# A change to a kernel

A Trainium2 kernel in Tile for eight cores. Each change is traced through the code before it is run; then its result is given, and at the end why.

## The inputs

From the reference program:

~~~python
kernel_name = 'mk_seq_preln_d1_jaxref_r4_5cbb7b'
_drawn_inputs = setup_float32
def setup_float32(seed: int=0):
    np.random.seed(seed)
    _w = jnp.asarray
    def _L0_attn_setup():
        import jax, jax.numpy as jnp
        import numpy as np
        B, S, E = (2, 1024, 256)
        H = 16
        W = 64
        def _chunk3(x):
            prev = jnp.pad(x[:, :-1], ((0, 0), (1, 0), (0, 0), (0, 0), (0, 0)))
            nxt = jnp.pad(x[:, 1:], ((0, 0), (0, 1), (0, 0), (0, 0), (0, 0)))
            return jnp.stack([prev, x, nxt], axis=-1)
        key = jax.random.key(0)
        ks = jax.random.split(key, 4)
        hs = jax.random.normal(ks[0], (B, S, E), jnp.float32)
        def lin(k):
            kw, kb = jax.random.split(k)
            return (jax.random.normal(kw, (E, E), jnp.float32) * 0.02, jax.random.normal(kb, (E,), jnp.float32) * 0.02)
        Wq, bq = lin(ks[1])
        Wk, bk = lin(ks[2])
        Wv, bv = lin(ks[3])
        return {'hidden_states': hs, 'Wq': Wq, 'bq': bq, 'Wk': Wk, 'bk': bk, 'Wv': Wv, 'bv': bv}
    _L0_attn_in = _L0_attn_setup()
    def _L0_ffn_setup():
        import jax, jax.numpy as jnp
        import numpy as np
        D = 256
        H = 1024
        E = 8
        TOPK = 2
        CAP_F = 1.25
        key = jax.random.key(0)
        ks = jax.random.split(key, 6)
        sc = 0.02
        return {'x': jax.random.normal(ks[0], (4, 512, D), jnp.float32), 'Wg': jax.random.normal(ks[1], (D, E), jnp.float32) * sc, 'bg': jnp.zeros((E,), jnp.float32), 'W1': jax.random.normal(ks[2], (E, D, H), jnp.float32) * sc, 'W2': jax.random.normal(ks[3], (E, D, H), jnp.float32) * sc, 'W3': jax.random.normal(ks[4], (E, H, D), jnp.float32) * sc}
    _L0_ffn_in = _L0_ffn_setup()
    _d = {'L0_attn_hidden_states': _L0_attn_in['hidden_states'], 'L0_attn_Wq': _L0_attn_in['Wq'], 'L0_attn_bq': _L0_attn_in['bq'], 'L0_attn_Wk': _L0_attn_in['Wk'], 'L0_attn_bk': _L0_attn_in['bk'], 'L0_attn_Wv': _L0_attn_in['Wv'], 'L0_attn_bv': _L0_attn_in['bv'], 'L0_ffn_Wg': _L0_ffn_in['Wg'], 'L0_ffn_bg': _L0_ffn_in['bg'], 'L0_ffn_W1': _L0_ffn_in['W1'], 'L0_ffn_W2': _L0_ffn_in['W2'], 'L0_ffn_W3': _L0_ffn_in['W3']}
    _x0 = _d['L0_attn_hidden_states']
    _d['L0_attn_hidden_states'] = jax.random.normal(jax.random.fold_in(jax.random.key(0), 1), (32, 512, 256), dtype=_x0.dtype)
    del _x0
    return _d
def setup_float32(seed=0):
    import zlib
    import numpy as np
    out = dict(_drawn_inputs(seed))
    spreads = {'L0_ffn_bg': (0.0, 0.749)}
    factors = {'L0_attn_Wq': 8.0,
     'L0_attn_bq': 8.0,
     'L0_attn_Wk': 8.0,
     'L0_attn_bk': 200.0,
     'L0_attn_bv': 2.787,
     'L0_ffn_Wg': 3.457,
     'L0_ffn_W1': 3.033,
     'L0_ffn_W2': 3.0,
     'L0_ffn_W3': 2.999}
    for name, (base, spread) in spreads.items():
        noise = np.random.default_rng([zlib.crc32(name.encode()), seed]).standard_normal(out[name].shape)
        drawn = base * np.exp(spread * noise) if base else spread * noise
        out[name] = jnp.asarray(drawn.astype(out[name].dtype))
    for name, factor in factors.items():
        out[name] = (out[name] * factor).astype(out[name].dtype)
    return out
def setup_inputs():
    return {k: jnp.asarray(v).astype(jnp.bfloat16) for k, v in setup_float32(0).items()}
~~~

## The kernel

This version passes the check below. Parts that the changes do not touch are left out, as marked.

~~~python
from contextlib import ExitStack
from itertools import chain
import concourse.bass as bass
import concourse.tile as tile
from concourse import mybir
from concourse.libnrt import PhysicalAddress, logical_to_physical_core_id
from concourse.masks import make_identity
from concourse.replica_groups import get_dma_mask_from_physical
from concourse.kernels.custom_comms.mesh import (
    tile_mesh_alltoall_device,
)
BF = mybir.dt.bfloat16
F16 = mybir.dt.float16
F32 = mybir.dt.float32
I32 = mybir.dt.int32
U32 = mybir.dt.uint32
ALU = mybir.AluOpType
ACTF = mybir.ActivationFunctionType
AX = mybir.AxisListType
NSTEP = 4
NE = 8
CAP = 2560
EPS = 1e-5
NT = 3
NPASS = 18 - NT
ROWS = (1024, 1536, 2048)
EARLY = 256
FLOORS = {1: 0, 2: 1}
VS = 4096
RW = 1216
FIELDS = {"x": (0, 256), "cnt": (1024, 9), "hot": (1060, 16), "wt": (1124, 2), "pos": (1132, 8), "tot": (1164, 9),
          "ms": (1200, 4)}
BIG = 65536.0
DEN_LO = 1e-20
DEN_HI = 1e30
REDO = 32
GROUPS = [list(range(8))]
def input_shard_spec():
    return {}
def bc(ap, shape):
    return ap.to_broadcast(shape)
def fld(buf, name):
    at, n = FIELDS[name]
    return buf[:, at:at + 4 * n].rearrange("p (t f) -> p t f", t=4)
class K:
    def __init__(self, tc, ins, outs):
        self.tc = tc
        self.nc = tc.nc
        self.ins = ins
        self.out = outs[0]
    def consts(self, pool, psum):
        nc, ins = self.nc, self.ins
        self.ident = pool.tile([128, 128], F16, name="ident")
        make_identity(nc, self.ident[:])
        self.identb = identb = pool.tile([128, 128], BF, name="identb")
        make_identity(nc, identb[:])
        wT = []
        for i, nm in enumerate(["Wq", "Wk", "Wv"]):
            w = pool.tile([128, 2, 256], BF, name="wld", bufs=3)
            nc.scalar.dma_start(w[:], ins["L0_attn_" + nm][:, :].rearrange("(t p) d -> p t d", p=128))
            ps = psum.tile([128, 2, 256], BF, name="tp", tag="tp")
# ... lines 62 to 66 left out
            o = pool.tile([128, 2, 256], BF, name="wT" + nm)
# ... lines 68 to 73 left out
        ones = pool.tile([128, 128], F16, name="ones")
        nc.vector.memset(ones[:], 1.0)
        self.ones = ones
        self.c128 = pool.tile([128, 128], F16, name="c128")
        nc.vector.memset(self.c128[:], 1.0 / 128)
        p0 = pool.tile([128, 1], F32, name="p0")
        self.p0 = p0
        self.pi = pi = pool.tile([128, 1], I32, name="pi")
        nc.gpsimd.iota(pi[:], [[0, 1]], base=0, channel_multiplier=1)
        pb = pool.tile([128, 1], I32, name="pb")
        nc.vector.tensor_single_scalar(pb[:], pi[:], 15, ALU.bitwise_and)
        nc.vector.tensor_single_scalar(p0[:], pb[:], 0.0, ALU.is_equal)
        po = pool.tile([128, 1], I32, name="po")
        nc.vector.tensor_single_scalar(po[:], pi[:], 16, ALU.bitwise_and)
        modd = pool.tile([128, 1], F32, name="modd")
        nc.vector.tensor_single_scalar(modd[:], po[:], 0.0, ALU.not_equal)
        meven = pool.tile([128, 1], F32, name="meven")
        nc.vector.tensor_single_scalar(meven[:], po[:], 0.0, ALU.is_equal)
        self.modd, self.meven = modd, meven
        self.iota8 = pool.tile([128, 8], U32, name="iota8")
        nc.gpsimd.iota(self.iota8[:], [[1, 8]], base=0, channel_multiplier=0)
        nc.vector.tensor_single_scalar(self.base_loc[:], self.iota8[:], float(VS), ALU.mult)
        self.mhalf = pool.tile([128, 4], F32, name="mhalf")
        nc.gpsimd.memset(self.mhalf[:], -0.5)
        bq16 = pool.tile([128, 2], BF, name="bq16")
# ... lines 99 to 101 left out
        self.bq = pool.tile([128, 2], F32, name="bq")
        nc.vector.tensor_single_scalar(self.bq[:], bq16[:], 0.25, ALU.mult)
        bk16 = pool.tile([128, 2], BF, name="bk16")
# ... lines 105 to 107 left out
        self.bv = pool.tile([128, 256], BF, name="bv")
        nc.scalar.dma_start(self.bv[:], ins["L0_attn_bv"][:].unsqueeze(0).to_broadcast([128, 256]))
        self.bg = pool.tile([128, 8], BF, name="bg")
        nc.scalar.dma_start(self.bg[:], ins["L0_ffn_bg"][:].unsqueeze(0).to_broadcast([128, 8]))
        self.Wg = pool.tile([128, 2, 8], BF, name="Wg")
        nc.scalar.dma_start(self.Wg[:], ins["L0_ffn_Wg"][:, :].rearrange("(k p) e -> p k e", p=128))
        bk32 = pool.tile([128, 2], F32, name="bk32")
        nc.vector.tensor_single_scalar(bk32[:], bk16[:], -1.0, ALU.mult)
        hm = pool.tile([128, 8], F32, name="hm")
        nc.gpsimd.memset(hm[:], 1.0)
        hm2 = pool.tile([128, 8], F32, name="hm2")
        nc.gpsimd.affine_select(hm2[:], hm[:], [[-16, 8]], ALU.is_ge, 0.0, base=0, channel_multiplier=1)
        hm3 = pool.tile([128, 8], F32, name="hm3")
        nc.gpsimd.affine_select(hm3[:], hm2[:], [[16, 8]], ALU.is_ge, 0.0, base=15, channel_multiplier=-1)
        self.BKn = pool.tile([128, 2, 8], F16, name="BKn")
        for g in range(2):
            nc.vector.tensor_scalar(self.BKn[:, g, :], hm3[:], bk32[:, g:g + 1], None, ALU.mult)
        def mask(name, pattern, base, cm, op):
            m = pool.tile([128, 128], F16, name=name)
            nc.gpsimd.affine_select(m[:], ones[:], pattern, op, 0.0, base=base, channel_multiplier=cm)
            return m
# ... lines 129 to 132 left out
        self.cnt = pool.tile([128, 2], I32, name="cnt")
        nc.gpsimd.iota(self.cnt[:, 0:1], [[0, 1]], base=0, channel_multiplier=1)
        nc.gpsimd.iota(self.cnt[:, 1:2], [[0, 1]], base=127, channel_multiplier=-1)
        self.i128 = pool.tile([128, 128], I32, name="i128")
        nc.gpsimd.iota(self.i128[:], [[1, 128]], base=0, channel_multiplier=0)
        ih = pool.tile([128, 8, 3], I32, name="ih")
        nc.gpsimd.iota(ih[:], [[VS // 128, 8], [1, 3]], base=0, channel_multiplier=0)
        self.hlist = pool.tile([128, 24], F16, name="hlist")
        self.hlist0 = pool.tile([128, 24], F16, name="hlist0")
        nc.gpsimd.tensor_copy(self.hlist0[:], ih[:].rearrange("p a b -> p (a b)"))
        nc.gpsimd.tensor_copy(self.hlist[:], ih[:].rearrange("p a b -> p (a b)"))
        self.ni = pool.tile([128, 16], I32, name="ni")
        nc.gpsimd.iota(self.ni[:], [[512, 4], [16, 4]], base=0, channel_multiplier=1)
        it = pool.tile([128, NPASS], I32, name="it")
        nc.gpsimd.iota(it[:], [[1, NPASS]], base=NT, channel_multiplier=0)
        self.itile = pool.tile([128, NPASS], F32, name="itile")
        nc.gpsimd.tensor_copy(self.itile[:], it[:])
    def late_consts(self):
        nc, pool, pi, p0 = self.nc, self.cst, self.pi, self.p0
        self.npad = cf = pool.tile([128, 2], F32, name="cf")
        nc.vector.tensor_copy(cf[:], self.cnt[:])
        self.haspad = ge1 = pool.tile([128, 2], F32, name="ge1")
        nc.vector.tensor_single_scalar(ge1[:], cf[:], 63.5, ALU.is_lt)
        z1 = pool.tile([128, 2], F32, name="z1")
# ... lines 157 to 162 left out
        self.m_all0 = pool.tile([128, 128], F16, name="m_all0")
        nc.vector.tensor_scalar(self.m_all0[:], self.ones[:], p0[:], None, ALU.mult)
        yield
        self.m_pre = pool.tile([128, 128], F16, name="m_pre")
        nc.vector.tensor_scalar(self.m_pre[:], self.m_lt[:], p0[:], None, ALU.mult)
        yield
        self.floor = pool.tile([128, 2, 8], F32, name="floor")
# ... lines 170 to 172 left out
        self.iota128 = pool.tile([128, 128], F16, name="iota128")
        nc.vector.tensor_copy(self.iota128[:], self.i128[:])
        yield
        p48 = pool.tile([128, 1], I32, name="p48")
        nc.vector.tensor_single_scalar(p48[:], pi[:], 4, ALU.arith_shift_right)
        p48f = pool.tile([128, 1], F32, name="p48f")
# ... lines 179 to 181 left out
        self.nidx = pool.tile([128, 16], F32, name="nidx")
        nc.vector.tensor_scalar(self.nidx[:], self.ni[:], p48f[:], None, ALU.add)
        yield
        self.trash = pool.tile([128, 1], F32, name="trash")
        nc.vector.tensor_single_scalar(self.trash[:], pi[:], -128.0, ALU.add)
    def load_weights(self, pool, es):
        nc, ins = self.nc, self.ins
        for e in es:
            w1 = pool.tile([128, 2, 1024], BF, name=f"W1_{e}", bufs=1)
            nc.sync.dma_start(w1[:], ins["L0_ffn_W1"][e].rearrange("(k p) h -> p k h", p=128))
            w2 = pool.tile([128, 2, 1024], BF, name=f"W2_{e}", bufs=1)
            nc.sync.dma_start(w2[:], ins["L0_ffn_W2"][e].rearrange("(k p) h -> p k h", p=128))
            w3 = pool.tile([128, 8, 256], BF, name=f"W3_{e}", bufs=1)
            nc.sync.dma_start(w3[:], ins["L0_ffn_W3"][e].rearrange("(k p) d -> p k d", p=128))
            self.W1.append(w1)
            self.W2.append(w2)
            self.W3.append(w3)
    def rstd(self, pool, mv, tag):
        nc = self.nc
        ve = pool.tile([128, 4], F32, name="ve", tag=tag + "ve")
        nc.vector.tensor_single_scalar(ve[:], mv[:, :, 1], EPS, ALU.add)
        r = pool.tile([128, 4], F32, name="rs", tag=tag + "rs")
        nc.gpsimd.tensor_tensor(r[:], ve[:], self.mhalf[:], ALU.pow)
        nb = pool.tile([128, 4], F32, name="nb", tag=tag + "nb")
        nc.gpsimd.tensor_tensor(nb[:], mv[:, :, 0], r[:], ALU.mult)
        nc.gpsimd.tensor_scalar(nb[:], nb[:], -1.0, None, ALU.mult)
        return ve, r, nb
    def load_x(self, j):
        nc = self.nc
        x = self.ins["L0_attn_hidden_states"]
        xt = self.apool.tile([128, 4, 256], BF, name=f"xt{j}", bufs=1)
        nc.sync.dma_start(
            xt[:], x[bass.ds(self.pid + 8 * j, 1), :, :].rearrange("b (t p) d -> p (b t) d", p=128)
        )
        self.xt.append(xt)
    def init_vb(self, g):
        memset, Vb = self.nc.gpsimd.memset, self.Vb[g]
        memset(Vb[0:64, :, :, 17:34], 0.0)
        memset(Vb[64:128, :, :, 0:17], 0.0)
        memset(Vb[0:64, :, :, 16:17], 1.0)
        memset(Vb[64:128, :, :, 33:34], 1.0)
    def init_p(self, g):
        self.nc.gpsimd.memset(self.P[g][:, :, :, 0:64], 0.0)
        self.nc.gpsimd.memset(self.P[g][:, :, :, 448:512], 0.0)
    def norm1(self, j):
        nc, pool = self.nc, self.apool
        xt = self.xt[j]
        st = pool.tile([128, 4, 6], F32, name="st")
        mv = pool.tile([128, 4, 2], F32, name="mv")
# ... lines 231 to 238 left out
        _, rs, nb = self.rstd(pool, mv, "a")
        xh = pool.tile([128, 4, 256], F16, name=f"xh{j % 3}", bufs=1)
# ... lines 241 to 252 left out
    def front(self, j, safe=False):
        nc, pool = self.nc, self.apool
        xt, xh = self.xt[j], self.xh[j]
        xT = pool.tile([128, 2, 576], F16, name="xT", bufs=1)
        QT = pool.tile([128, 2, 512], F16, name="QT")
        Kb = pool.tile([128, 2, 8, 2, 64], F16, name="Kb")
# ... lines 259 to 268 left out
        for g in range(2):
            for W in (self.WqT, self.WkT):
                ps = self.pp.tile([128, 512], F32, name="pj", tag="pj")
# ... lines 272 to 278 left out
                else:
                    Kr = pool.tile([128, 512], F16, name="Kr")
# ... lines 281 to 286 left out
        for w in range(4):
            sh = w // 2
            ps = self.pp.tile([128, 2, 256], F32, name="pj", tag="pj")
# ... lines 290 to 309 left out
        ps = self.pp.tile([128, 2, 16], F32, name="pj", tag="pj")
# ... lines 311 to 320 left out
    def scores(self, j, g, k):
        nc = self.nc
        xt, QT, Kb, Vb, pad = self.fr[j]
        P = self.P[g]
        lo = 128 if k == 0 else 64
        hi = 384 if k == 3 else 448
        tiles = [self.psS.tile([128, 2, 512], F32, name=f"S{h}", tag=f"S{h}") for h in range(2)]
# ... lines 328 to 344 left out
    def pv(self, j, g, m):
        nc, pool = self.nc, self.apool
        xt, QT, Kb, Vb, pad = self.fr[j]
        P = self.P[g]
        if g == 0 and m == 0:
            self.at.append(pool.tile([128, 4, 256], F32, name="at"))
            self.dn.append(pool.tile([128, 64], F32, name="dn"))
        po = self.po.tile([128, 136], F32, name="po", tag="po")
# ... lines 353 to 363 left out
    def finish_pv(self):
        if self.evac is None:
            return
        nc, pool = self.nc, self.apool
        j, g, m, po = self.evac
        self.evac = None
        at, dn, pad = self.at[j], self.dn[j], self.fr[j][4]
        pov = po[:].rearrange("p (h d) -> p h d", d=17)
        rec = dn[:, (m * 2 + g) * 8:(m * 2 + g + 1) * 8]
        if m in (0, 3):
            den = pool.tile([128, 8], F32, name="den")
            nc.vector.scalar_tensor_tensor(
                den[:], pad[:, m // 3, g * 8:(g + 1) * 8], self.npad[:, m // 3:m // 3 + 1], pov[:, :, 16],
                ALU.mult, ALU.add,
            )
            yield 1
            nc.vector.reciprocal(rec, den[:])
        else:
            nc.vector.reciprocal(rec, pov[:, :, 16])
        yield 1
        nc.vector.tensor_tensor(
            at[:, m, g * 128:(g + 1) * 128].rearrange("p (h d) -> p h d", d=16),
            pov[:, :, 0:16],
            rec.unsqueeze(2).to_broadcast([128, 8, 16]),
            ALU.mult,
        )
    def attention(self):
        nc, E = self.nc, mybir.EngineType
        with self.tc.manual_schedule(engines={E.PE, E.Activation, E.DVE, E.Pool}):
# ... lines 393 to 404 left out
            next(norms)
            def run(gens):
                more, busy = set(), list(gens)
                while busy:
                    turn, busy = busy, []
                    for p in turn:
                        r = next(p, 0)
                        if r == 1:
                            busy.append(p)
                        elif r is None:
                            more.add(p)
                return [p for p in gens if p in more]
            def step(others, posts):
                if i < 8 * NSTEP or self.idx[0] is not None:
                    return run(others + posts)
                first = run(others + posts[:1])
                return run(first) + posts[1:]
            live = [self.ffn_units()]
            while i < 8 * NSTEP + 4:
                if i == 0:
                    self.init_p(1)
                if i == 4:
                    self.init_vb(1)
                    fronts.append(self.late_consts())
                if i % 8 == 3 and i < 8 * NSTEP - 8:
                    fronts.append(self.front(i // 8 + 1))
                if i % 8 == 1 and 8 < i < 8 * NSTEP + 4:
                    posts.append(self.post(i // 8 - 1))
                both = step([self.finish_pv()] + fronts, posts)
                fronts, posts = [p for p in both if p in fronts], [p for p in both if p in posts]
                if i < 4:
                    fronts = run(run(fronts))
                if i < 8 * NSTEP:
                    j, r = divmod(i, 8)
                    self.scores(j, r // 4, r % 4)
                if 4 <= i < 8 * NSTEP + 4:
                    j, r = divmod(i - 4, 8)
                    self.pv(j, r // 4, r % 4)
                both = step(fronts, posts)
                fronts, posts = [p for p in both if p in fronts], [p for p in both if p in posts]
                if i < 2 or i % 2 == 0:
                    next(norms, None)
                if i == 8 * NSTEP:
                    junk = self.apool.tile([128, 1], F32, name="junk1", bufs=1)
                    nc.scalar.activation(junk[:], self.p0[:], ACTF.Silu)
                if i == 8 * NSTEP + 1:
                    self.load_last()
                if i >= 8 * NSTEP:
                    self.pump()
                i += 1
            run([self.finish_pv()])
            while posts or live:
                posts, live = step([], posts), run(live)
                self.pump()
                if not posts and self.over is None:
                    posts, self.over = [self.overflow(self.apool, self.po, "po")], 0
    def load_last(self):
        nc, ins, e = self.nc, self.ins, NE - 1
        w = self.ap1.tile([128, 3, 2048], BF, name="w7", tag="P0")
        views = []
        for i, (nm, k) in enumerate((("W1", 2), ("W2", 2), ("W3", 8))):
            v = w[:, i, :].rearrange("p (k h) -> p k h", k=k)
            nc.sync.dma_start(v, ins["L0_ffn_" + nm][e].rearrange("(k p) h -> p k h", p=128))
            views.append(v)
        for lst, v in zip((self.W1, self.W2, self.W3), views):
            lst.append(v)
    def pump(self):
        c = len(self.sent)
        self.tick += 1
        if c == NT * NE or self.idx[c // NE] is None or (c >= 12 and self.taken < 4 * (c // 4 - 2)):
            return
        if c % 4 == 0:
            t = f"xh{(1 + c // 4) % 3}"
            self.xr.append(self.apool.tile([128, 4, 256], F16, name="xr" + t, tag=t, bufs=1))
        ph, e = divmod(c, NE)
        self.nc.gpsimd.indirect_dma_start(
            self.xr[c // 4][:, c % 4, :], None, self.xin[ph][:, :],
            bass.IndirectOffsetOnAxis(ap=self.idx[ph][0][:, e:e + 1], axis=0),
        )
        self.sent.append(self.tick)
    def ffn_units(self):
# ... lines 486 to 488 left out
        ys = [pool.tile([128, 4, 256], BF, name="y4", tag="xT", bufs=1)]
        def place(c):
            if c == 2 * NE:
                ys.append(pool.tile([128, 4, 256], BF, name="y4b", tag="x2T", bufs=1))
            return ys[c // 4 % len(ys)][:, c % 4, :]
        def T(c):
            ps = self.pp.tile([128, 2, 128], F16, name="ftp0", tag="pj")
            for k in range(2):
                nc.tensor.transpose(ps[:, k, :], self.xr[c // 4][:, c % 4, k * 128:(k + 1) * 128], self.ident[:])
            self.taken = c + 1
            yield
            XT[c] = pool.tile([128, 2, 128], F16, name="XT0", tag="Kr")
            nc.scalar.copy(XT[c][:], ps[:])
        def A(c, u):
            if u == 0:
                hs[c] = pool.tile([128, 8, 128], BF, name="h0", tag="Kb")
            ps = self.psS.tile([128, 2, 4, 128], F32, name=f"ab{u}", tag=f"S{u}")
# ... lines 506 to 513 left out
            sl = pool.tile([128, 4, 128], F32, name="sl0", tag="QT")
# ... lines 515 to 517 left out
        def W(c):
            ph, e = divmod(c, NE)
            _, didx, inf = self.idx[ph]
            py = self.pp.tile([128, 256], F32, name="py0", tag="pj")
# ... lines 522 to 535 left out
        def here(c):
            return c < len(self.sent) and self.tick - self.sent[c] >= 2
# ... lines 538 to 559 left out
        live = []
# ... lines 561 to 569 left out
    def early(self, c):
        nc = self.nc
        if c == 2 * NE - 2:
            self.eb = self.ap1.tile([128, 2, 4096], BF, name="eb", tag="P1")
            self.cc = self.tc.collective(replica_groups=GROUPS, shared_outs=[self.eb[:, 0]], sems=4)
            self.ce = self.cc.__enter__()
        if c == 2 * NE - 1:
            nc.sync.dma_start(
                self.eb[0:16, 1], self.yy[128:128 + EARLY, :].rearrange("(p i) f -> p (i f)", i=16)
            )
        for n in {2 * NE: (0, 1), 2 * NE + 1: (2, 3)}.get(c, ()):
            part, sem = slice(n * 1024, n * 1024 + 1024), self.ce.sems[n]
            inc = self.ce.remote_dma_broadcast_einops(
                self.eb[:, 0, part], self.eb[0:16, 1, part], remote_sem=sem, repeat="R p f -> S (R p) f",
            )
            self.ce.wait_inc(sem, inc, acquire=[self.eb[:, 0, part]])
            if n == 3:
                self.cc.__exit__(None, None, None)
    def early_out(self, c):
        for r in {18: (0, 1), 19: (2, 3), 20: (4, 5), 21: (6, 7)}.get(c, ()):
            self.nc.scalar.dma_start(self.oview()[0:EARLY // 16, r], self.eb[16 * r:16 * r + 16, 0])
    def oview(self):
        return self.out.rearrange("b (t r p) d -> (b t) r (p d)", r=8, p=16)
    def transposes(self, src, pool, tag):
        nc = self.nc
        ps = pool.tile([128, 2, 512], F16, name="tp", tag=tag)
        for t in range(4):
            for k in range(2):
                nc.tensor.transpose(
                    ps[:, k, t * 128:(t + 1) * 128], src[:, t, k * 128:(k + 1) * 128], self.ident[:]
                )
        return ps
    def post(self, j):
        nc, pool = self.nc, self.apool
        last = j == NSTEP - 1
        psum, tag = ((self.po, "po"), (self.pp, "pj"))[j % 2]
        xt, x1, dn = self.xt[j], self.at[j], self.dn[j]
        st = pool.tile([128, 4, 6], F32, name="st2")
        mv = pool.tile([128, 4, 2], F32, name="mv2")
        for t in range(5):
# ... lines 610 to 613 left out
            if t < 4:
                yield
                add = (nc.vector if last else nc.gpsimd).tensor_tensor
                add(x1[:, t, :], x1[:, t, :], xt[:, t, :], ALU.add)
                yield
        ve, rs, nb = self.rstd(pool, mv, "b")
        yield
        snd = pool.tile([128, RW], F16, name="snd")
        sx, cnt, hot, wt, ms = (fld(snd, n) for n in ("x", "cnt", "hot", "wt", "ms"))
        for t in range(4):
            if last and t >= 2:
                nc.scalar.activation(
                    sx[:, t, :], x1[:, t, :], ACTF.Identity, bias=nb[:, t:t + 1], scale=rs[:, t:t + 1]
                )
            else:
                (nc.vector if last or (j == 1 and t > 1) else nc.gpsimd).tensor_scalar(
                    sx[:, t, :], x1[:, t, :], rs[:, t:t + 1], nb[:, t:t + 1], ALU.mult, ALU.add
                )
        yield
        gd = pool.tile([128, 2, 64], F32, name="gd")
        bad = pool.tile([128, 1], F32, name="bad")
# ... lines 635 to 639 left out
        if not last:
            yield
            yield
        nc.vector.tensor_scalar(
            cnt[:, :, 8:9], bad[:].unsqueeze(1).to_broadcast([128, 4, 1]), -1.0, 1.0, ALU.mult, ALU.add
        )
        nc.vector.tensor_mul(mv[:, :, 1], ve[:], rs[:])
        yield 1
        nc.vector.tensor_copy(ms[:, :, 0:2], mv[:])
        yield 1
        nc.vector.tensor_sub(ms[:, :, 2:4], mv[:], ms[:, :, 0:2])
        yield
        xT = pool.tile([128, 2, 512], F16, name="x2T", bufs=1)
        tp = self.transposes(sx, psum, tag)
        yield
        if j > 3:
            nc.scalar.copy(xT[:], tp[:])
        else:
            nc.vector.tensor_copy(xT[:], tp[:])
        yield
        pg = psum.tile([128, 4, 8], F32, name="pg", tag=tag)
# ... lines 661 to 665 left out
        yield
        lg = pool.tile([128, 4, 8], F32, name="lg")
        nc.vector.tensor_tensor(lg[:], pg[:], self.bg[:].unsqueeze(1).to_broadcast([128, 4, 8]), ALU.add)
        yield 1
        mx = pool.tile([128, 4, 8], F32, name="mx")
        mi = pool.tile([128, 4, 8], U32, name="mi")
# ... lines 672 to 678 left out
        dv = pool.tile([128, 4], F32, name="dv")
        nc.vector.tensor_sub(dv[:], mx[:, :, 1], mx[:, :, 0])
        o12 = hot.rearrange("p t (c e) -> p t c e", c=2)
        nc.vector.tensor_tensor(
            o12, self.iota8[:].unsqueeze(1).unsqueeze(1).to_broadcast([128, 4, 2, 8]),
            mi[:, :, 0:2].unsqueeze(3).to_broadcast([128, 4, 2, 8]), ALU.is_equal,
        )
        yield 1
        nc.vector.tensor_add(cnt[:, :, 0:8], hot[:, :, 0:8], hot[:, :, 8:16])
        yield
        th = pool.tile([128, 4], F32, name="th")
        nc.scalar.activation(th[:], dv[:], ACTF.Tanh, scale=0.5)
        pc = psum.tile([128, 5, 9], F32, name="pc", tag=tag)
        for t in range(4):
            for u in range(t + 1):
                nc.tensor.matmul(
                    pc[:, t, 0:8],
                    (self.tri_incl if u == t else self.ones)[:],
                    cnt[:, u, 0:8],
                    start=(u == 0),
                    stop=(u == t),
                )
        for u in range(4):
            nc.tensor.matmul(pc[:, 4, :], self.ones[:], cnt[:, u, :], start=(u == 0), stop=(u == 3))
        yield
        nc.vector.tensor_copy(fld(snd, "pos"), pc[:, 0:4, 0:8])
        nc.vector.tensor_copy(fld(snd, "tot"), pc[:, 4:5, :].to_broadcast([128, 4, 9]))
        nc.vector.tensor_scalar(wt[:, :, 0], th[:], -0.5, 0.5, ALU.mult, ALU.add)
        nc.vector.tensor_scalar(wt[:, :, 1], th[:], 0.5, 0.5, ALU.mult, ALU.add)
        rcv = self.apool.tile([128, RW], F16, name="rcv")
        rx, rcnt, rhot, rwt, rtot, rms = (fld(rcv, n) for n in ("x", "cnt", "hot", "wt", "tot", "ms"))
        tile_mesh_alltoall_device(
            self.tc, rcv[:], snd[:], "R (S p) f -> S (R p) f", replica_groups=GROUPS
        )
        for ph in range(max(0, j - 1), NT):
            for t in range(4):
                nc.sync.dma_start(self.nview(self.xin[ph], j, t), rx[:, t, :])
        for _ in range((15, 7, 7, 5)[j]):
            yield
        S = [128, 4, 8]
        pr = psum.tile([128, 7, 9], F32, name="pr", tag=tag)
        for t in range(4):
            for u in range(4):
                m = self.m_le if u < t else (self.m_eq if u == t else self.m_lt)
                nc.tensor.matmul(pr[:, t, 0:8], m[:], rcnt[:, u, 0:8], start=(u == 0), stop=(u == 3))
        nc.tensor.matmul(pr[:, 5, :], self.m_pre[:], rtot[:, 0, :], start=True, stop=True)
        for u in range(4):
            nc.tensor.matmul(pr[:, 4, 0:8], self.ones[:], rcnt[:, u, 0:8], start=(u == 0), stop=(u == 3))
        nc.tensor.matmul(pr[:, 6, :], self.m_all0[:], rtot[:, 0, :], start=True, stop=True)
        yield
        slot = pool.tile(S, F32, name="slot")
        gp = pool.tile([128, 8], F32, name="gp")
        seq = pool.tile(S, F32, name="seq")
# ... lines 732 to 735 left out
        yield 1
        nc.vector.tensor_tensor(seq[:], fld(rcv, "pos"), gp[:].unsqueeze(1).to_broadcast(S), ALU.add)
        nc.vector.tensor_tensor(self.base_loc[:], pr[:, 4, 0:8], self.base_loc[:], ALU.add)
        yield 1
        nc.vector.tensor_scalar(seq[:], seq[:], CAP + 0.5, BIG, ALU.is_gt, ALU.mult)
        nc.vector.tensor_tensor(self.base_glb[:], pr[:, 6, :], self.base_glb[:], ALU.add)
        vals = self.vals[:, j]
        for a in range(2):
            eng = nc.vector if last else nc.gpsimd
            eng.tensor_copy(vals[:, a, :, 0], self.nidx[:, j * 4:(j + 1) * 4])
            eng.tensor_copy(vals[:, a, :, 1], rwt[:, :, a])
        yield
        nc.vector.tensor_add(slot[:], slot[:], seq[:])
        yield 1
        prod = pool.tile([128, 2, 4, 8], F32, name="prod")
        nc.vector.tensor_tensor(
            prod[:], rhot.rearrange("p t (c e) -> p c t e", c=2),
            slot[:].unsqueeze(1).to_broadcast([128, 2, 4, 8]), ALU.mult,
        )
        yield 1
        ia = pool.tile([128, 8], F32, name="ia")
        nc.vector.tensor_reduce(ia[:], prod[:].rearrange("p c t e -> p (c t) e"), AX.X, ALU.add)
        yield
        ii = pool.tile([128, 8], I32, name="ii")
        nc.vector.tensor_copy(ii[:], ia[:])
        yield 1
        hl = pool.tile([128, 2, 8], I32, name="hl")
        nc.vector.tensor_single_scalar(hl[:, 0], ii[:], 7, ALU.arith_shift_right)
        nc.vector.tensor_single_scalar(hl[:, 1], ii[:], 127, ALU.bitwise_and)
        yield 1
        hf = self.hf[:, j]
        nc.vector.tensor_copy(hf, hl[:])
        if j in FLOORS:
            nc.vector.tensor_tensor(self.base_loc[:], self.base_loc[:], self.floor[:, FLOORS[j]], ALU.max)
        yield
        parts = []
        yield from self.digits(pool, hf, vals, parts)
        yield
        pi = psum.tile([128, 2, 24], F32, name="pi", tag=tag)
        self.invert(pi, parts)
        yield
        if j == 0:
            nc.vector.tensor_copy(self.info[:], pi[:])
        else:
            nc.vector.tensor_tensor(self.info[:], pi[:], self.info[:], ALU.add)
            yield 1
            yield from self.finish_route(j - 1)
            for _ in range(0 if self.safe else 3):
                self.pump()
        yield
        rm = pool.tile([128, 4, 2], F32, name="rm")
        nc.vector.tensor_add(rm[:], rms[:, :, 0:2], rms[:, :, 2:4])
        res = pool.tile([128, 4, 256], BF, name="res", bufs=1)
        for t in range(4):
            if j == 1:
                nc.scalar.activation(
                    res[:, t, :], rx[:, t, :], ACTF.Identity, bias=rm[:, t, 0:1], scale=rm[:, t, 1:2]
                )
            else:
                (nc.vector if j > 1 else nc.gpsimd).tensor_scalar(
                    res[:, t, :], rx[:, t, :], rm[:, t, 1:2], rm[:, t, 0:1], ALU.mult, ALU.add
                )
                if j > 1:
# ... lines 799 to 801 left out
    def digits(self, pool, hf, vals, parts, fast=True):
        nc = self.nc
        eq = pool.tile([128, 8, 24], F16, name="eq")
        nc.vector.tensor_tensor(
            eq[:], self.hlist[:].unsqueeze(1).to_broadcast([128, 8, 24]),
            hf[:, 0].unsqueeze(2).to_broadcast([128, 8, 24]), ALU.is_equal,
        )
        yield 1
        oh = pool.tile([128, 8, 2, 24], F16, name="oh", bufs=1)
        nc.vector.tensor_tensor(
            oh[:], eq[:].unsqueeze(2).to_broadcast([128, 8, 2, 24]),
            vals.rearrange("p a t c -> p (a t) c").unsqueeze(3).to_broadcast([128, 8, 2, 24]), ALU.mult,
        )
        yield
        ols = []
        for i in range(8):
            ol = pool.tile([128, 128], F16, name="ol", bufs=8)
            (nc.vector if fast or i < 5 else nc.gpsimd).tensor_scalar(
                ol[:], self.iota128[:], hf[:, 1, i:i + 1], None, ALU.is_equal
            )
            ols.append(ol)
            if i == 3:
                yield
        parts.extend((ols, oh))
    def invert(self, pi, parts):
        ols, oh = parts
        for i in range(8):
            self.nc.tensor.matmul(pi[:], ols[i][:], oh[:, i], start=(i == 0), stop=(i == 7))
    def nview(self, d, j, t):
        return d[j * 512:(j + 1) * 512, :].rearrange("(r t p) f -> t r p f", r=8, t=4)[t]
    def finish_route(self, ph):
# ... lines 833 to 835 left out
        f = self.cst.tile([128, 2, NE], F32, name=f"inf{ph}")
# ... lines 837 to 839 left out
        gidx = self.cst.tile([128, n], I32, name=f"gidx{ph}")
        didx = self.cst.tile([128, n], I32, name=f"didx{ph}")
        d = self.cst.tile([128, n], F32, name=f"d{ph}")
        z = self.cst.tile([128, n], F32, name=f"z{ph}")
        nc.vector.tensor_copy(gidx[:], f2[:, 0])
        nc.vector.tensor_single_scalar(z[:], f2[:, 1], 0.0, ALU.is_equal)
        nc.vector.tensor_scalar(d[:], f2[:, 0], -1.0, self.trash[:], ALU.mult, ALU.add)
        self.idx[ph] = (gidx, didx, f2)
        yield 1
        nc.vector.tensor_mul(d[:], d[:], z[:])
        yield 1
        nc.vector.scalar_tensor_tensor(didx[:], d[:], 128.0, f2[:, 0], ALU.add, ALU.add)
    def ffn(self, ph, e):
        nc, pool = self.nc, self.fpool
        gidx, didx, inf = self.idx[ph]
        xr = pool.tile([128, 256], F16, name="xr", bufs=3)
        nc.gpsimd.indirect_dma_start(
            xr[:], None, self.xin[ph][:, :], bass.IndirectOffsetOnAxis(ap=gidx[:, e:e + 1], axis=0)
        )
        ps = self.ptf.tile([128, 2, 128], F16, name="ftp", tag="ftp")
        for k in range(2):
            nc.tensor.transpose(ps[:, k, :], xr[:, k * 128:(k + 1) * 128], self.ident[:])
        XT = pool.tile([128, 2, 128], F16, name="XT")
        nc.vector.tensor_copy(XT[:], ps[:])
        h = pool.tile([128, 8, 128], BF, name="h")
        for u in range(2):
            pa = self.pab.tile([128, 4, 128], F32, name="pa", tag="pa")
            pb = self.pab.tile([128, 4, 128], F32, name="pb", tag="pb")
# ... lines 868 to 874 left out
            sl = pool.tile([128, 4, 128], F32, name="sl", tag="sl")
            nc.scalar.activation(sl[:], pa[:], ACTF.Silu)
            nc.vector.tensor_tensor(h[:, u * 4:(u + 1) * 4, :], sl[:], pb[:], ALU.mult)
        py = self.pyp.tile([128, 256], F32, name="py", tag="py")
        for hh in range(8):
            nc.tensor.matmul(py[:], h[:, hh, :], self.W3[e][:, hh, :], start=(hh == 0), stop=(hh == 7))
        y = pool.tile([128, 256], BF, name="y", bufs=4)
# ... lines 882 to 886 left out
    def run(self):
        nc, tc = self.nc, self.tc
        self.pid = nc.sync.partition_id()
        self.safe, self.over = False, None
        self.xr, self.sent, self.tick, self.taken = [], [], 0, 0
        with ExitStack() as outer:
            def sb(name, bufs=1, st=outer):
                return st.enter_context(tc.sbuf_pool(name=name, bufs=bufs))
            def pm(name, bufs=1, st=outer):
                return st.enter_context(tc.psum_pool(name=name, bufs=bufs))
            self.cst = cst = sb("cst")
            dram = outer.enter_context(tc.tile_pool(name="dram", bufs=1, space=bass.MemoryType.DRAM))
            self.xin = [dram.tile([ROWS[p], 256], F16, name=f"xin{p}") for p in range(NT)]
            self.yy = dram.tile([ROWS[-1] + 128, 256], BF, name="yy")
            self.hf = cst.tile([128, NSTEP, 2, 8], F32, name="hf")
            self.vals = cst.tile([128, NSTEP, 2, 4, 2], F16, name="vals")
            self.info = cst.tile([128, 2, 24], F32, name="info")
            self.idx = [None] * NT
            self.base_loc = cst.tile([128, 8], F32, name="base_loc")
            self.base_glb = cst.tile([128, 9], F32, name="base_glb")
            nc.vector.memset(self.base_glb[:], 0.0)
            with tc.psum_pool(name="pt0", bufs=3) as pt0:
                self.consts(cst, pt0)
            self.zt = cst.tile([128, 256], BF, name="zt")
            nc.gpsimd.memset(self.zt[:], 0.0)
            with ExitStack() as mid:
                self.wts = sb("wts", 1, mid)
                self.W1, self.W2, self.W3 = [], [], []
                self.apool = sb("att", 2, mid)
                self.po = pm("po", 2, mid)
                with ExitStack() as inn:
                    self.ap1 = ap1 = sb("att1", 1, inn)
                    self.psS, self.pp = pm("psS", 1, inn), pm("pp", 2, inn)
                    self.P = [ap1.tile([128, 4, 4, 512], BF, name=f"P{g}") for g in range(2)]
                    self.Vb = [ap1.tile([128, 8, 8, 34], F16, name=f"Vb{g}") for g in range(2)]
                    self.pad = [ap1.tile([128, 2, 16], F32, name=f"pad{g}") for g in range(2)]
                    self.xt, self.xh, self.fr, self.at, self.dn = [], [], [], [], []
                    for j in range(NSTEP):
                        self.load_x(j)
                    self.attention()
            code = self.over
            n = nc.values_load(code[0:1, 0:1], min_val=0, max_val=NPASS + REDO)
            with tc.If(n == 0, preferred_fallthrough_block=True) as cmp:
                self.tail(1)
            with cmp.Else():
                with ExitStack() as again:
                    self.wts = sb("wts2", 1, again)
                    self.apool = sb("att3", 2, again)
                    self.po = pm("po2", 2, again)
                    self.W1, self.W2, self.W3 = [], [], []
                    self.load_weights(self.wts, range(NE - 1))
                    with tc.If(n < REDO):
                        self.extra(n, sb, pm)
                    with tc.If(n >= REDO):
                        self.redo(sb, pm)
                self.tail(0)
    def tail(self, q0):
        nc, tc = self.nc, self.tc
        with tc.sbuf_pool(name="fin", bufs=1) as fp:
            fa = fp.tile([128, 7, 4096], BF, name="fa")
            yv = self.yy[128:, :].rearrange("(p i) f -> p (i f)", i=16)
            NQ = 8
            with tc.collective(replica_groups=GROUPS, shared_outs=[fa[:]], sems=NQ) as cc:
                for arm in tc.SwitchCoreId([mybir.EngineType.Pool], n=256):
# ... lines 951 to 966 left out
                    else:
                        cc.wait_entry_barrier(synchronizes=[fa[:]])
                        for q in range(q0, NQ):
                            cc.wait_inc(
                                cc.sems[q], sum(m.bit_count() for m in masks[1:]), acquire=[fa[16 * q:16 * q + 16]]
                            )
# ... lines 973 to 978 left out
    def ffn_pools(self, sb, pm, st):
        self.fpool = sb("ffn", 2, st)
        self.pab, self.ptf, self.pyp = pm("pab", 2, st), pm("ptf", 1, st), pm("pyp", 1, st)
        for w in (self.W1, self.W2, self.W3):
            del w[NE - 1:]
        self.load_weights(self.fpool, [NE - 1])
    def redo(self, sb, pm):
# ... lines 986 to 989 left out
        self.safe = True
# ... lines 991 to 993 left out
        with ExitStack() as inn:
            ap1 = sb("att2", 1, inn)
            self.spool = sb("safe", 2, inn)
            self.pp, self.psr = pm("pp", 2, inn), pm("psr", 2, inn)
            self.Vb = [ap1.tile([128, 8, 8, 34], F16, name=f"Vb{g}") for g in range(2)]
            self.pad = [ap1.tile([128, 2, 16], F32, name=f"pad{g}") for g in range(2)]
            self.Ps = [ap1.tile([128, 4, 128], BF, name=f"Ps{g}") for g in range(2)]
            self.nopad = ap1.tile([128, 2], F32, name="nopad")
# ... lines 1002 to 1022 left out
    def extra(self, n, sb, pm):
        with ExitStack() as inn:
            self.ffn_pools(sb, pm, inn)
            with self.tc.For_i(0, n):
                self.extra_pass()
    def safe_attention(self, j):
        nc, pool = self.nc, self.spool
        xt, QT, Kb, Vb, pad = self.fr[j]
        mx = pool.tile([128, 4, 16], F32, name="smx")
        for m in range(4):
            c0, c1 = max(0, 2 * m - 1), min(8, 2 * m + 3)
            for g in range(2):
                for r in range(4):
                    rows, h = slice(r * 32, (r + 1) * 32), g * 8 + 2 * r
                    ps = self.psr.tile([128, c1 - c0, 2, 64], F32, name="sr", tag="sr")
# ... lines 1038 to 1048 left out
        for i in range(2):
            pm = pool.tile([128, 16], F32, name="spm")
            nc.vector.tensor_scalar(pm[:], pad[:, i], self.nopad[:, i:i + 1], None, ALU.add)
            nc.vector.tensor_max(mx[:, 3 * i], mx[:, 3 * i], pm[:])
        nm = pool.tile([128, 2, 4, 16], BF, name="snm")
        nc.vector.tensor_single_scalar(nm[:, 0], mx[:], -1.0, ALU.mult)
        res = pool.tile([128, 4, 16], F32, name="sres")
# ... lines 1056 to 1062 left out
        self.at.append(self.apool.tile([128, 4, 256], F32, name="at"))
        self.dn.append(self.apool.tile([128, 64], F32, name="dn"))
        for m in range(4):
            for g in range(2):
                po = self.po.tile([128, 136], F32, name="po", tag="po")
                for r in range(4):
                    rows, h = slice(r * 32, (r + 1) * 32), g * 8 + 2 * r
                    L = pool.tile([128, 2, 2, 64], BF, name="sL")
                    nc.vector.tensor_copy(L[:], nm[:, :, m, h:h + 2].unsqueeze(3).to_broadcast([128, 2, 2, 64]))
                    P = self.Ps[r % 2]
                    ps = self.psr.tile([128, 4, 128], F32, name="sk", tag="sk")
# ... lines 1074 to 1095 left out
    def overflow(self, pool, psum, tag):
        nc = self.nc
        ti = pool.tile([128, 2, NSTEP, 8], I32, name="ti", bufs=1)
        nc.vector.tensor_copy(ti[:, 0], self.hf[:, :, 0, :])
        nc.vector.tensor_single_scalar(ti[:, 1], ti[:, 0], 31, ALU.bitwise_and)
        tf = pool.tile([128, 2, NSTEP * 8], F32, name="tf", bufs=1)
# ... lines 1102 to 1106 left out
        top = pool.tile([128, 1], F32, name="top", bufs=1)
        nc.vector.tensor_add(tf[:, 0], tf[:, 0], tf[:, 1])
        nc.vector.tensor_reduce(top[:], tf[:, 0], AX.X, ALU.max)
        hit = pool.tile([128, NPASS], F16, name="hit", bufs=1)
        nc.vector.tensor_scalar(hit[:], self.itile[:], top[:], None, ALU.is_le)
        yield
        ps = psum.tile([128, NPASS], F32, name="po_hit", tag=tag)
        nc.tensor.matmul(ps[:], self.ones[:], hit[:], start=True, stop=True)
        yield
        need = pool.tile([128, NPASS + 1], F32, name="need", bufs=1)
        nc.vector.tensor_single_scalar(need[:, 0:NPASS], ps[:], 0.5, ALU.is_ge)
        nc.vector.tensor_reduce(need[:, NPASS:], need[:, 0:NPASS], AX.X, ALU.add)
        bad = pool.tile([128, 1], F32, name="badg", bufs=1)
        nc.vector.tensor_scalar(bad[:], self.base_glb[:, 8:9], 0.5, float(REDO), ALU.is_ge, ALU.mult)
        self.over = self.cst.tile([128, 1], I32, name="over")
        nc.vector.tensor_add(self.over[:], need[:, NPASS:], bad[:])
    def extra_pass(self):
        nc, pool = self.nc, self.fpool
        nc.vector.tensor_single_scalar(self.hlist[:], self.hlist[:], 1.0, ALU.add)
        pi = self.pyp.tile([128, 2, 24], F32, name="pi2", tag="py")
# ... lines 1127 to 1135 left out
        for _ in self.finish_route(NT - 1):
# ... lines 1137 to 1139 left out
def kernel(tc, ins, outs):
    K(tc, ins, outs).run()
~~~

## The check

Each version is built for the chip and then run in the instruction-level simulator with its race detector on. The run must end, and the outputs must be finite and agree with the reference within bounds. A version can fail by a data race, a semaphore race, a deadlock, NaN or inf, wrong values, a read of memory that it has not written, or a refusal by the build. The simulator fills memory that was never written with NaN and refuses most reads of bytes that still belong to an earlier tile. Tile gives a tile its slot at its first write; tiles of one tag take their slots in the order in which the code first writes them, while other ready work may be reordered; a deadlock over slots is found when the kernel is built.

## Change 1, to the kernel above

~~~diff
--- before.py
+++ after.py
@@ -6,9 +6,6 @@
 from concourse.libnrt import PhysicalAddress, logical_to_physical_core_id
 from concourse.masks import make_identity
 from concourse.replica_groups import get_dma_mask_from_physical
-from concourse.kernels.custom_comms.mesh import (
-    tile_mesh_alltoall_device,
-)
 BF = mybir.dt.bfloat16
 F16 = mybir.dt.float16
 F32 = mybir.dt.float32
@@ -450,6 +447,8 @@
                 if i == 8 * NSTEP + 1:
                     self.load_last()
                 if i >= 8 * NSTEP:
+                    live = run(live)
+                if self.idx[0] is not None:
                     self.pump()
                 i += 1
             run([self.finish_pv()])
@@ -601,7 +600,7 @@
         return ps
     def post(self, j):
         nc, pool = self.nc, self.apool
-        last = j == NSTEP - 1
+        last, quick = j == NSTEP - 1, j == 1 and not self.safe
         psum, tag = ((self.po, "po"), (self.pp, "pj"))[j % 2]
         xt, x1, dn = self.xt[j], self.at[j], self.dn[j]
         st = pool.tile([128, 4, 6], F32, name="st2")
@@ -629,7 +628,8 @@
                 (nc.vector if last or (j == 1 and t > 1) else nc.gpsimd).tensor_scalar(
                     sx[:, t, :], x1[:, t, :], rs[:, t:t + 1], nb[:, t:t + 1], ALU.mult, ALU.add
                 )
-        yield
+        if not quick:
+            yield
         gd = pool.tile([128, 2, 64], F32, name="gd")
         bad = pool.tile([128, 1], F32, name="bad")
         nc.vector.tensor_single_scalar(gd[:, 0, :], dn[:], 1.0 / DEN_HI, ALU.is_ge)
@@ -637,7 +637,7 @@
         nc.vector.scalar_tensor_tensor(gd[:, 1, :], dn[:], 1.0 / DEN_LO, gd[:, 0, :], ALU.is_le, ALU.mult)
         yield 1
         nc.vector.tensor_reduce(bad[:], gd[:, 1, :], AX.X, ALU.min)
-        if not last:
+        if not last and not quick:
             yield
             yield
         nc.vector.tensor_scalar(
@@ -663,6 +663,10 @@
                 nc.tensor.matmul(
                     pg[:, t, :], xT[:, k, t * 128:(t + 1) * 128], self.Wg[:, k, :], start=(k == 0), stop=(k == 1)
                 )
+        rcv = self.apool.tile([128, RW], F16, name="rcv")
+        rx, rcnt, rhot, rwt, rtot, rms = (fld(rcv, n) for n in ("x", "cnt", "hot", "wt", "tot", "ms"))
+        cm = self.tc.collective(replica_groups=GROUPS, shared_outs=[rcv[:]], sems=1)
+        cc = cm.__enter__()
         yield
         lg = pool.tile([128, 4, 8], F32, name="lg")
         nc.vector.tensor_tensor(lg[:], pg[:], self.bg[:].unsqueeze(1).to_broadcast([128, 4, 8]), ALU.add)
@@ -705,15 +709,15 @@
         nc.vector.tensor_copy(fld(snd, "tot"), pc[:, 4:5, :].to_broadcast([128, 4, 9]))
         nc.vector.tensor_scalar(wt[:, :, 0], th[:], -0.5, 0.5, ALU.mult, ALU.add)
         nc.vector.tensor_scalar(wt[:, :, 1], th[:], 0.5, 0.5, ALU.mult, ALU.add)
-        rcv = self.apool.tile([128, RW], F16, name="rcv")
-        rx, rcnt, rhot, rwt, rtot, rms = (fld(rcv, n) for n in ("x", "cnt", "hot", "wt", "tot", "ms"))
-        tile_mesh_alltoall_device(
-            self.tc, rcv[:], snd[:], "R (S p) f -> S (R p) f", replica_groups=GROUPS
-        )
+        inc = cc.remote_dma_broadcast_einops(
+            rcv[:], snd[:], remote_sem=cc.sems[0], rearrange="R (S p) f -> S (R p) f"
+        )
+        cc.wait_inc(cc.sems[0], inc, acquire=[rcv[:]])
+        cm.__exit__(None, None, None)
         for ph in range(max(0, j - 1), NT):
             for t in range(4):
                 nc.sync.dma_start(self.nview(self.xin[ph], j, t), rx[:, t, :])
-        for _ in range((15, 7, 7, 5)[j]):
+        for _ in range((7, 5, 7, 5)[j]):
             yield
         S = [128, 4, 8]
         pr = psum.tile([128, 7, 9], F32, name="pr", tag=tag)
@@ -744,7 +748,7 @@
             eng = nc.vector if last else nc.gpsimd
             eng.tensor_copy(vals[:, a, :, 0], self.nidx[:, j * 4:(j + 1) * 4])
             eng.tensor_copy(vals[:, a, :, 1], rwt[:, :, a])
-        yield
+        yield 1 if quick else None
         nc.vector.tensor_add(slot[:], slot[:], seq[:])
         yield 1
         prod = pool.tile([128, 2, 4, 8], F32, name="prod")
@@ -755,7 +759,7 @@
         yield 1
         ia = pool.tile([128, 8], F32, name="ia")
         nc.vector.tensor_reduce(ia[:], prod[:].rearrange("p c t e -> p (c t) e"), AX.X, ALU.add)
-        yield
+        yield 1 if quick else None
         ii = pool.tile([128, 8], I32, name="ii")
         nc.vector.tensor_copy(ii[:], ia[:])
         yield 1
@@ -767,9 +771,9 @@
         nc.vector.tensor_copy(hf, hl[:])
         if j in FLOORS:
             nc.vector.tensor_tensor(self.base_loc[:], self.base_loc[:], self.floor[:, FLOORS[j]], ALU.max)
-        yield
+        yield 1 if quick else None
         parts = []
-        yield from self.digits(pool, hf, vals, parts)
+        yield from self.digits(pool, hf, vals, parts, quick)
         yield
         pi = psum.tile([128, 2, 24], F32, name="pi", tag=tag)
         self.invert(pi, parts)
@@ -799,7 +803,7 @@
                     yield
         for t in range(4):
             nc.sync.dma_start(self.nview(self.yy[128:, :], j, t), res[:, t, :])
-    def digits(self, pool, hf, vals, parts, fast=True):
+    def digits(self, pool, hf, vals, parts, quick=False):
         nc = self.nc
         eq = pool.tile([128, 8, 24], F16, name="eq")
         nc.vector.tensor_tensor(
@@ -816,11 +820,11 @@
         ols = []
         for i in range(8):
             ol = pool.tile([128, 128], F16, name="ol", bufs=8)
-            (nc.vector if fast or i < 5 else nc.gpsimd).tensor_scalar(
+            nc.vector.tensor_scalar(
                 ol[:], self.iota128[:], hf[:, 1, i:i + 1], None, ALU.is_equal
             )
             ols.append(ol)
-            if i == 3:
+            if i == 3 and not quick:
                 yield
         parts.extend((ols, oh))
     def invert(self, pi, parts):
~~~

### Trace

1. Hunks in order.
 - Import of `tile_mesh_alltoall_device` removed.
 - `attention`: `live = run(live)` for i >= 32; `self.pump()` moves from i >= 32 to "idx[0] is set" (touches `xr`, tags xh0..xh2, `tick`).
 - `post`: name `quick` (j == 1, not safe); two yield sites dropped for it.
 - `rcv`, its fields and a collective with `sems=1` move up to just after the `pg` matmuls.
 - The library all-to-all becomes `remote_dma_broadcast_einops`, `wait_inc`, `__exit__`.
 - Delay (15, 7, 7, 5) becomes (7, 5, 7, 5); three yields become `yield 1` for quick.
 - `digits`: `fast` becomes `quick`; all `ol` on VectorE; the i == 3 yield is conditional.

2. Names. The only printed call of the import was in `post`, now replaced. `digits(..., quick)` binds the fifth positional parameter. `extra_pass` is partly left out; whether it passes `fast=` by keyword cannot be seen. `yield 1 if quick else None` parses as a yield of the conditional; `run` treats 1 as "resume in the same round" and None as "keep for the next".

3. The new transfer. Enter: `shared_outs=[rcv[:]]`, `rcv` not yet written. `early` already uses this form: enter at c = 14, remote DMAs at c = 16 and 17, `wait_inc` with acquire, then exit, with yields between. The new code has the same order: enter, matmuls for `pc`, the copies that fill `snd`, remote DMA, `wait_inc(cc.sems[0], inc, acquire=[rcv[:]])`, exit. One semaphore receives one transfer and one wait takes the returned count. The shape [128, RW] with "R (S p) f -> S (R p) f" is the string given to the old call. The keyword is `rearrange` where `early` writes `repeat`; its acceptance is not shown by a printed line.

4. Is all of `snd` written before the send? x, cnt, ms, wt, pos and tot are written above it, hot by `o12`. These lines did not move. The first reads of `rcv` (`rx` to `xin`, `rcnt` in `pr`) come after the acquire, so they follow the landed data.

5. Can two collectives be open at once? Posts start at i = 9, 17, 25, 33, and a trip has two `step` calls, so neighbouring posts start 16 resumes apart. The collective is open from the `pg` resume to the `pc` resume, about three resumes. Post 1 saves about seven yields by `quick`, part of them before the window, which leaves well over ten between windows. `early` at c = 14 needs `idx[1]`, set by post 2 after its receive delay. Post 2 has had 22 resumes by i = 35 and needs roughly 33, so that is about eleven trips into the final loop. Post 3 has six resumes by i = 35 and about 17 at that point, near its own window; chunk 14 then needs six more chunks past c = 8. No overlap follows from these counts, though the left-out yields keep them approximate.

6. The `rcv` slot: two buffers, so post j waits for post j-2's readers. Post 2 enters at about resume 15, i near 32; post 0 began at i = 9 with a shortened delay and is finished. Post 3 enters in the final loop; post 1 is at resume 32 by i = 32 and needs about 28. Earlier allocation does not put a reader behind its successor.

7. Shortened delays: can post 1 overtake post 0 on `base_loc`, `base_glb`, `info`? Post 0 drops eight yields, post 1 about nine. The start lead is 16, post 0's delay exceeds post 1's by two, and the quick sites cost about seven more. A lead of roughly seven resumes remains, so `info` is copied by j = 0 before j = 1 adds. `late_consts` starts at i = 4 and `nidx` is used by post 0 near i = 20; it is ready.

8. Early `pump`. `idx[0]` is set in post 1 at about resume 26, i near 30. `xr` for c = 0..3 takes tag xh1, c = 4..7 xh2, c = 8..11 xh0. The old owners are `xh` of j = 1, 2, 3, read by `front`, whose last instance begins at i = 19. The gather from `xin[0]` needs rows of j = 0 and 1, and posts 0 and 1 have issued those writes before post 1's `finish_route`. Tile orders both accesses.

9. FFN from i = 32. `scores` ends at i = 31, so S0, S1, QT and Kb are past their last writes in program order. `P0` for expert 7 is last read by `pv` at i = 31; `load_last` runs at i = 33, before that trip's `run(live)`, and chunk 7 cannot be reached at i = 32. The Silu `junk` line at i = 32 precedes it too. The `pj` tag (two slots) serves post 1, post 3, `ftp0` and `py0`. Post tiles and `ftp0` are each read in the next resume; `py0`'s span is left out. Post 1 finishes near i = 31, so it meets the FFN less than under its longer delay.

10. Does an FFN result reach `yy` before the residual `res`? If `W` adds into rows that post writes afterwards, values are lost. Phase 0 needs post 1's `res`: j == 1 has no yield in its loop, so its `yy` writes come about one resume after `finish_route`, near i = 31, before the first `run(live)`. That closes phase 0. Phase 1 needs post 2's `res`, which yields inside its loop (j > 1), about five resumes after `idx[1]`. The FFN now has four more trips behind it, so its backlog when `idx[1]` arrives is smaller. Chunk 8 still has to pass T, the XT copy, two A halves and W. The lines that pace this are left out, so no failure can be derived; it stays the thinnest margin.

11. `ol` on VectorE: fp16 `iota128`, fp32 per-partition scalar, fp16 output, eight slots with eight tiles; already the default branch. No space grows: `rcv` keeps its tag and size.

12. Weighing: no printed line yields a race, a bad read or an illegal operand. The riskiest new access is the peers' write into `rcv` under the early-opened collective, closed by `shared_outs=[rcv[:]]` and `wait_inc(..., acquire=[rcv[:]])`. Remaining doubt lies in the `rearrange` keyword, the hidden `digits` call and the phase 1 margin. The forecast is a pass.

Verdict before the run: it passes the check (chance of passing: 69 in 100).

### Result

The version passed the check.

## Why change 1 passed

A near version read memory that it had not written, or went out of bounds:

~~~text
concourse.bass_interp.WorkerFailure: Worker process crashed during simulation: 1 (exit code 1), 2 (exit code 1), 3 (exit code 1), 4 (exit code 1), 5 (exit code 1), 6 (exit code 1), 7 (exit code 1), 8 (exit code 1)
Worker 1 raised RuntimeError: Attempt to read data for sbuf tensor info_107 (id: 8) accessed memory that's uninitialized
(The other workers' errors are in this exception's `raised`, and on stderr.)
~~~

From that version to this one:

~~~diff
--- before.py
+++ after.py
@@ -718,5 +718,5 @@
             for t in range(4):
                 nc.sync.dma_start(self.nview(self.xin[ph], j, t), rx[:, t, :])
-        for _ in range((15, 5, 7, 5)[j]):
+        for _ in range((7, 5, 7, 5)[j]):
             yield
         S = [128, 4, 8]
~~~

The break that the near version shows is post 1 overtaking post 0 on `self.info`. Post 0 writes it first with `nc.vector.tensor_copy(self.info[:], pi[:])`. Post 1 then reads it in `nc.vector.tensor_tensor(self.info[:], pi[:], self.info[:], ALU.add)`. Only emission order puts the copy first.

The deciding rule comes from the code: up to i = 31 a `step` call resumes a generator once, `yield 1` costs no resume, and neighbouring posts start 8 trips, so 16 resumes, apart.

Counting printed bare yields, post 1 passes 24 before the add and reaches it on resume 25, which is 41 on post 0's clock. With delay 7, post 0 passes 33 and copies on resume 34, seven resumes ahead. Left-out yields that both posts run would shift both equally.

The near version differs only in `(15, 5, 7, 5)[j]`. On printed yields post 0 then copies on resume 42, one after post 1's add. Its message names `info_107` as uninitialized, which fits that add. The cut from 15 to 7 restores the order.

In the kernel before, delay 15 was safe: post 1 kept its extra yields and delay 7, so its add was, on printed yields, its own resume 34. That falls on step 48 of post 0's clock, since from i = 32 `step` resumes the first post twice while `idx[0]` is None; post 0's copy came on 42.

On a chip. No chip run of this version is shown, and a pass in the simulator leaves that open.

The trace in hindsight. Step 7 decided it: it asked whether post 1 can overtake on `info`, and its "lead of roughly seven resumes" recounts to exactly seven on printed yields.

False or loose details. Step 5, "leaves well over ten between windows": on printed yields post 0 exits on resume 19 and post 1 enters on its resume 13, clock 29, so the gap is ten; no overlap still holds. Step 7, "near i = 20": post 0 reads `nidx` on resume 27, at i = 22 on printed yields. Steps 8 to 10 put `idx[0]` near i = 30 and the end of post 1 near i = 31; on printed yields these are resumes 25 and 26, both at i = 29. Step 9, "meets the FFN less than under its longer delay": in the kernel before, post 1 ended by i = 33 on printed yields and `live` ran only in the final loop, so they did not meet there either.

The pass settles the doubt about `rearrange` in step 3 and about the hidden `digits` call in step 2. Steps 5, 9 and 10 lean on left-out lines of `ffn_units`; step 10's phase 1 margin was never derived, and the pass shows only that it held here.

To carry over. When a change removes yields from one of several generators that share an accumulator, recount each generator's resumes to its first write and first read, including the start offset. A shortened later stage can overtake the stage that initialises the buffer.
